# Focal-modulation stage: merging the level-0 and level-2 gated contexts before the transpose and the Wh matmuls

A Trainium2 kernel in raw Bass, reviewed for correctness before it was run.

## The reference

~~~python
import numpy as np
import jax
import jax.numpy as jnp
def _softmax(x, axis=-1):
    return jax.nn.softmax(x, axis=axis)
def _gelu(x):
    return jax.nn.gelu(x, approximate=True)
def _silu(x):
    return jax.nn.silu(x)
def _sigmoid(x):
    return jax.nn.sigmoid(x)
def _layernorm(x, axis=-1, eps=1e-05):
    m = jnp.mean(x, axis=axis, keepdims=True)
    v = jnp.var(x, axis=axis, keepdims=True)
    return (x - m) / jnp.sqrt(v + eps)
def _scatter_add(tgt, idx, src, axis=0):
    return tgt.at[idx].add(src)
def _segment_sum(src, seg, n):
    return jax.ops.segment_sum(src, seg, n)
kernel_name = 'mk_metaformer_d2_conv_nhwc128_r4_4540d4'
def setup_inputs(seed: int=0):
    np.random.seed(seed)
    _w = jnp.asarray
    def _rec_inputs():
        import jax
        import jax.numpy as jnp
        _gk = jax.random.key(seed)
        x = -0.0003482 + 1 * jax.random.normal(jax.random.fold_in(_gk, 1), (16, 24, 24, 32), jnp.float32)
        return x
    x = _rec_inputs()
    def _L0_conv_setup():
        import jax, jax.numpy as jnp
        import numpy as np
        B, H, W, C = (16, 24, 24, 32)
        FOCAL_LEVEL = 3
        FOCAL_WINDOW = 3
        FOCAL_FACTOR = 2
        LN_EPS = 0.001
        def dwconv_same(x, k):
            return jax.lax.conv_general_dilated(x, k, window_strides=(1, 1), padding='SAME', dimension_numbers=('NHWC', 'HWIO', 'NHWC'), feature_group_count=x.shape[-1])
        key = jax.random.key(seed)
        ks = jax.random.split(key, 12)
        s = 0.02
        out_f = 2 * C + (FOCAL_LEVEL + 1)
        inp = {'x': jax.random.normal(ks[0], (B, H, W, C), dtype=jnp.float32), 'Wf': jax.random.normal(ks[1], (C, out_f), dtype=jnp.float32) * s, 'bf': jnp.zeros((out_f,), dtype=jnp.float32), 'Wh': jax.random.normal(ks[2], (C, C), dtype=jnp.float32) * s, 'bh': jnp.zeros((C,), dtype=jnp.float32), 'gamma': jnp.ones((C,), dtype=jnp.float32), 'beta': jnp.zeros((C,), dtype=jnp.float32), 'Wp': jax.random.normal(ks[3], (C, C), dtype=jnp.float32) * s, 'bp': jnp.zeros((C,), dtype=jnp.float32)}
        for l in range(FOCAL_LEVEL):
            kk = FOCAL_FACTOR * l + FOCAL_WINDOW
            inp[f'k{l}'] = jax.random.normal(ks[4 + l], (kk, kk, 1, C), dtype=jnp.float32) * s
        return inp
    _L0_conv_all = _L0_conv_setup()
    _L0_conv_in = {k: v for k, v in _L0_conv_all.items() if k in ('Wf', 'bf', 'k0', 'k1', 'k2', 'Wh', 'bh', 'gamma', 'beta', 'Wp', 'bp')}
    del _L0_conv_all
    def _L0_ffn_setup():
        import jax, jax.numpy as jnp
        import numpy as np
        BN_EPS = 1e-05
        key = jax.random.key(seed)
        k1, k2, k3 = jax.random.split(key, 3)
        B, T, I, H = (16, 512, 32, 32)
        x = jax.random.normal(k1, (B, T, I), dtype=jnp.float32)
        W = jax.random.normal(k2, (H, I), dtype=jnp.float32) * (1.0 / np.sqrt(I))
        V = jnp.linalg.qr(jax.random.normal(k3, (H, H), dtype=jnp.float32))[0]
        gamma = jnp.ones((H,), dtype=jnp.float32)
        beta = jnp.zeros((H,), dtype=jnp.float32)
        return {'x': x, 'W': W, 'V': V, 'gamma': gamma, 'beta': beta}
    _L0_ffn_all = _L0_ffn_setup()
    _L0_ffn_in = {k: v for k, v in _L0_ffn_all.items() if k in ('W', 'V', 'gamma', 'beta')}
    del _L0_ffn_all
    def _L1_conv_setup():
        import jax, jax.numpy as jnp
        from jax import lax
        import numpy as np
        D_MODEL = 32
        D_STATE = 16
        D_CONV = 4
        EXPAND = 2
        D_INNER = EXPAND * D_MODEL
        DT_RANK = (D_MODEL + 15) // 16
        B, H, W = (2, 28, 28)
        def _mamba(x, in_w, conv_w, conv_b, x_w, dt_w, dt_b, A_log, D, out_w):
            Bn, L, _ = x.shape
            xz = x @ in_w.T
            xc, z = jnp.split(xz, 2, axis=-1)
            xt = jnp.transpose(xc, (0, 2, 1))
            xt = lax.conv_general_dilated(xt, conv_w[:, None, :], window_strides=(1,), padding=[(D_CONV - 1, 0)], feature_group_count=D_INNER)
            xt = xt + conv_b[None, :, None]
            xc = jax.nn.silu(jnp.transpose(xt, (0, 2, 1)))
            dbl = xc @ x_w.T
            dt, Bm, Cm = jnp.split(dbl, [DT_RANK, DT_RANK + D_STATE], axis=-1)
            dt = jax.nn.softplus(dt @ dt_w.T + dt_b)
            A = -jnp.exp(A_log)
            dA = jnp.exp(dt[..., None] * A)
            dBx = dt[..., None] * Bm[:, :, None, :] * xc[..., None]
            def step(h, inp):
                dA_t, dBx_t, C_t = inp
                h = dA_t * h + dBx_t
                y = jnp.einsum('bds,bs->bd', h, C_t)
                return (h, y)
            h0 = jnp.zeros((Bn, D_INNER, D_STATE), x.dtype)
            _, ys = lax.scan(step, h0, (jnp.swapaxes(dA, 0, 1), jnp.swapaxes(dBx, 0, 1), jnp.swapaxes(Cm, 0, 1)))
            y = jnp.swapaxes(ys, 0, 1) + xc * D
            y = y * jax.nn.silu(z)
            return y @ out_w.T
        key = jax.random.key(seed)
        ks = jax.random.split(key, 8)
        s = 0.02
        return {'x': jax.random.normal(ks[0], (B, H, W, D_MODEL), jnp.float32), 'in_w': jax.random.normal(ks[1], (2 * D_INNER, D_MODEL), jnp.float32) * s, 'conv_w': jax.random.normal(ks[2], (D_INNER, D_CONV), jnp.float32) * s, 'conv_b': jnp.zeros((D_INNER,), jnp.float32), 'x_w': jax.random.normal(ks[3], (DT_RANK + 2 * D_STATE, D_INNER), jnp.float32) * s, 'dt_w': jax.random.normal(ks[4], (D_INNER, DT_RANK), jnp.float32) * s, 'dt_b': jax.random.normal(ks[5], (D_INNER,), jnp.float32) * 0.1, 'A_log': jnp.tile(jnp.log(jnp.arange(1, D_STATE + 1, dtype=jnp.float32)), (D_INNER, 1)), 'D': jnp.ones((D_INNER,), jnp.float32), 'out_w': jax.random.normal(ks[6], (D_MODEL, D_INNER), jnp.float32) * s}
    _L1_conv_all = _L1_conv_setup()
    _L1_conv_in = {k: v for k, v in _L1_conv_all.items() if k in ('in_w', 'conv_w', 'conv_b', 'x_w', 'dt_w', 'dt_b', 'A_log', 'D', 'out_w')}
    del _L1_conv_all
    def _L1_ffn_setup():
        import jax, jax.numpy as jnp
        import numpy as np
        B, N, D, C, E, K = (8, 2048, 32, 32, 8, 2)
        key = jax.random.key(seed)
        k0, k1, k2 = jax.random.split(key, 3)
        x = jax.random.normal(k0, (B, N, D), dtype=jnp.float32)
        router_w = jax.random.normal(k1, (D, E), dtype=jnp.float32) * 0.05
        router_b = jnp.zeros((E,), dtype=jnp.float32)
        expert_w = jax.random.normal(k2, (E, D, C), dtype=jnp.float32) * (1.0 / np.sqrt(D))
        expert_b = jnp.zeros((E, C), dtype=jnp.float32)
        return {'x': x, 'router_w': router_w, 'router_b': router_b, 'expert_w': expert_w, 'expert_b': expert_b}
    _L1_ffn_all = _L1_ffn_setup()
    _L1_ffn_in = {k: v for k, v in _L1_ffn_all.items() if k in ('router_w', 'router_b', 'expert_w', 'expert_b')}
    del _L1_ffn_all
    return {'x': x, 'L0_conv_Wf': _L0_conv_in['Wf'], 'L0_conv_bf': _L0_conv_in['bf'], 'L0_conv_k0': _L0_conv_in['k0'], 'L0_conv_k1': _L0_conv_in['k1'], 'L0_conv_k2': _L0_conv_in['k2'], 'L0_conv_Wh': _L0_conv_in['Wh'], 'L0_conv_bh': _L0_conv_in['bh'], 'L0_conv_gamma': _L0_conv_in['gamma'], 'L0_conv_beta': _L0_conv_in['beta'], 'L0_conv_Wp': _L0_conv_in['Wp'], 'L0_conv_bp': _L0_conv_in['bp'], 'L0_ffn_W': _L0_ffn_in['W'], 'L0_ffn_V': _L0_ffn_in['V'], 'L0_ffn_gamma': _L0_ffn_in['gamma'], 'L0_ffn_beta': _L0_ffn_in['beta'], 'L1_conv_in_w': _L1_conv_in['in_w'], 'L1_conv_conv_w': _L1_conv_in['conv_w'], 'L1_conv_conv_b': _L1_conv_in['conv_b'], 'L1_conv_x_w': _L1_conv_in['x_w'], 'L1_conv_dt_w': _L1_conv_in['dt_w'], 'L1_conv_dt_b': _L1_conv_in['dt_b'], 'L1_conv_A_log': _L1_conv_in['A_log'], 'L1_conv_D': _L1_conv_in['D'], 'L1_conv_out_w': _L1_conv_in['out_w'], 'L1_ffn_router_w': _L1_ffn_in['router_w'], 'L1_ffn_router_b': _L1_ffn_in['router_b'], 'L1_ffn_expert_w': _L1_ffn_in['expert_w'], 'L1_ffn_expert_b': _L1_ffn_in['expert_b']}
def reference(x, L0_conv_Wf, L0_conv_bf, L0_conv_k0, L0_conv_k1, L0_conv_k2, L0_conv_Wh, L0_conv_bh, L0_conv_gamma, L0_conv_beta, L0_conv_Wp, L0_conv_bp, L0_ffn_W, L0_ffn_V, L0_ffn_gamma, L0_ffn_beta, L1_conv_in_w, L1_conv_conv_w, L1_conv_conv_b, L1_conv_x_w, L1_conv_dt_w, L1_conv_dt_b, L1_conv_A_log, L1_conv_D, L1_conv_out_w, L1_ffn_router_w, L1_ffn_router_b, L1_ffn_expert_w, L1_ffn_expert_b):
    import jax
    import jax.numpy as jnp
    def _L0_conv_ref(x, Wf, bf, k0, k1, k2, Wh, bh, gamma, beta, Wp, bp):
        import jax, jax.numpy as jnp
        import numpy as np
        B, H, W, C = (16, 24, 24, 32)
        FOCAL_LEVEL = 3
        FOCAL_WINDOW = 3
        FOCAL_FACTOR = 2
        LN_EPS = 0.001
        def dwconv_same(x, k):
            return jax.lax.conv_general_dilated(x, k, window_strides=(1, 1), padding='SAME', dimension_numbers=('NHWC', 'HWIO', 'NHWC'), feature_group_count=x.shape[-1])
        gelu = lambda t: jax.nn.gelu(t, approximate=False)
        y = jnp.einsum('bhwc,cd->bhwd', x, Wf) + bf
        q = y[..., :C]
        ctx = y[..., C:2 * C]
        gates = y[..., 2 * C:]
        ctx_all = jnp.zeros_like(ctx)
        for l, k in enumerate((k0, k1, k2)):
            ctx = gelu(dwconv_same(ctx, k))
            ctx_all = ctx_all + ctx * gates[..., l:l + 1]
        ctx_global = gelu(jnp.mean(ctx, axis=(1, 2), keepdims=True))
        ctx_all = ctx_all + ctx_global * gates[..., FOCAL_LEVEL:]
        modulator = jnp.einsum('bhwc,cd->bhwd', ctx_all, Wh) + bh
        x_out = q * modulator
        mu = jnp.mean(x_out, axis=-1, keepdims=True)
        var = jnp.mean(jnp.square(x_out - mu), axis=-1, keepdims=True)
        x_out = (x_out - mu) * jax.lax.rsqrt(var + LN_EPS) * gamma + beta
        x_out = jnp.einsum('bhwc,cd->bhwd', x_out, Wp) + bp
        return x_out
    def _L0_ffn_ref(x, W, V, gamma, beta):
        import jax, jax.numpy as jnp
        import numpy as np
        BN_EPS = 1e-05
        B, T, H = (x.shape[0], x.shape[1], W.shape[0])
        Wx = jnp.einsum('bti,hi->bth', x, W)
        flat = Wx.reshape(B * T, H)
        mean = jnp.mean(flat, axis=0)
        var = jnp.var(flat, axis=0)
        Wx = ((flat - mean) * jax.lax.rsqrt(var + BN_EPS) * gamma + beta).reshape(B, T, H)
        Vt = V.T
        def step(yt, wx_t):
            yt = jax.nn.sigmoid(wx_t + yt @ Vt)
            return (yt, yt)
        y0 = jnp.zeros((B, H), dtype=Wx.dtype)
        _, ys = jax.lax.scan(step, y0, jnp.swapaxes(Wx, 0, 1))
        return jnp.swapaxes(ys, 0, 1)
    def _L1_conv_ref(x, in_w, conv_w, conv_b, x_w, dt_w, dt_b, A_log, D, out_w):
        import jax, jax.numpy as jnp
        from jax import lax
        import numpy as np
        D_MODEL = 32
        D_STATE = 16
        D_CONV = 4
        EXPAND = 2
        D_INNER = EXPAND * D_MODEL
        DT_RANK = (D_MODEL + 15) // 16
        B, H, W = (2, 28, 28)
        def _mamba(x, in_w, conv_w, conv_b, x_w, dt_w, dt_b, A_log, D, out_w):
            Bn, L, _ = x.shape
            xz = x @ in_w.T
            xc, z = jnp.split(xz, 2, axis=-1)
            xt = jnp.transpose(xc, (0, 2, 1))
            xt = lax.conv_general_dilated(xt, conv_w[:, None, :], window_strides=(1,), padding=[(D_CONV - 1, 0)], feature_group_count=D_INNER)
            xt = xt + conv_b[None, :, None]
            xc = jax.nn.silu(jnp.transpose(xt, (0, 2, 1)))
            dbl = xc @ x_w.T
            dt, Bm, Cm = jnp.split(dbl, [DT_RANK, DT_RANK + D_STATE], axis=-1)
            dt = jax.nn.softplus(dt @ dt_w.T + dt_b)
            A = -jnp.exp(A_log)
            dA = jnp.exp(dt[..., None] * A)
            dBx = dt[..., None] * Bm[:, :, None, :] * xc[..., None]
            def step(h, inp):
                dA_t, dBx_t, C_t = inp
                h = dA_t * h + dBx_t
                y = jnp.einsum('bds,bs->bd', h, C_t)
                return (h, y)
            h0 = jnp.zeros((Bn, D_INNER, D_STATE), x.dtype)
            _, ys = lax.scan(step, h0, (jnp.swapaxes(dA, 0, 1), jnp.swapaxes(dBx, 0, 1), jnp.swapaxes(Cm, 0, 1)))
            y = jnp.swapaxes(ys, 0, 1) + xc * D
            y = y * jax.nn.silu(z)
            return y @ out_w.T
        Bn, Hn, Wn, C = x.shape
        x_flat = x.reshape(Bn, Hn * Wn, C)
        params = (in_w, conv_w, conv_b, x_w, dt_w, dt_b, A_log, D, out_w)
        y_fwd = _mamba(x_flat, *params)
        y_bwd = jnp.flip(_mamba(jnp.flip(x_flat, axis=1), *params), axis=1)
        return (y_fwd + y_bwd).reshape(Bn, Hn, Wn, C)
    def _L1_ffn_ref(x, router_w, router_b, expert_w, expert_b):
        import jax, jax.numpy as jnp
        import numpy as np
        B, N, D, C, E, K = (8, 2048, 32, 32, 8, 2)
        router_probs = jax.nn.softmax(x @ router_w + router_b, axis=-1)
        top_p, top_i = jax.lax.top_k(router_probs, K)
        top_p = top_p / jnp.sum(top_p, axis=-1, keepdims=True)
        expert_out = jnp.einsum('bnd,edc->bnec', x, expert_w) + expert_b
        gathered = jnp.take_along_axis(expert_out, top_i[..., None], axis=2)
        return jnp.einsum('bnk,bnkc->bnc', top_p, gathered)
    def _gn(v, G=32, eps=1e-05):
        B_, H_, W_, C_ = v.shape
        g = v.reshape(B_, H_, W_, G, C_ // G)
        m = jnp.mean(g, axis=(1, 2, 4), keepdims=True)
        s = jnp.var(g, axis=(1, 2, 4), keepdims=True)
        return ((g - m) / jnp.sqrt(s + eps)).reshape(v.shape)
    def _ln_c(v, eps=1e-06):
        m = jnp.mean(v, axis=-1, keepdims=True)
        s = jnp.var(v, axis=-1, keepdims=True)
        return (v - m) / jnp.sqrt(s + eps)
    def _ln_t(v, eps=1e-05):
        m = jnp.mean(v, axis=-1, keepdims=True)
        s = jnp.var(v, axis=-1, keepdims=True)
        return (v - m) / jnp.sqrt(s + eps)
    def _to_tokens(v):
        B_, H_, W_, C_ = v.shape
        return v.reshape(B_, H_ * W_, C_)
    def _from_tokens(t, like):
        return t.reshape(like.shape)
    x = x + _L0_conv_ref(_ln_c(x), L0_conv_Wf, L0_conv_bf, L0_conv_k0, L0_conv_k1, L0_conv_k2, L0_conv_Wh, L0_conv_bh, L0_conv_gamma, L0_conv_beta, L0_conv_Wp, L0_conv_bp)
    t = _to_tokens(x)
    t = t + _L0_ffn_ref(_ln_t(t), L0_ffn_W, L0_ffn_V, L0_ffn_gamma, L0_ffn_beta)
    x = _from_tokens(t, x)
    x = x + _L1_conv_ref(_ln_c(x), L1_conv_in_w, L1_conv_conv_w, L1_conv_conv_b, L1_conv_x_w, L1_conv_dt_w, L1_conv_dt_b, L1_conv_A_log, L1_conv_D, L1_conv_out_w)
    t = _to_tokens(x)
    t = t + _L1_ffn_ref(_ln_t(t), L1_ffn_router_w, L1_ffn_router_b, L1_ffn_expert_w, L1_ffn_expert_b)
    x = _from_tokens(t, x)
    return x
_drawn_inputs = setup_inputs
def setup_inputs(seed=0):
    import zlib
    import numpy as np
    out = dict(_drawn_inputs(seed))
    spreads = {'L0_conv_bf': (0.0, 0.1),
     'L0_conv_bh': (0.0, 0.1),
     'L0_conv_gamma': (1.0, 0.2),
     'L0_conv_beta': (0.0, 0.1),
     'L0_conv_bp': (0.0, 0.1),
     'L0_ffn_gamma': (1.0, 0.2),
     'L0_ffn_beta': (0.0, 0.1),
     'L1_conv_conv_b': (0.0, 0.434),
     'L1_conv_D': (1.0, 0.6),
     'L1_ffn_router_b': (0.0, 0.1),
     'L1_ffn_expert_b': (0.0, 0.1)}
    factors = {'L0_conv_k0': 8.0,
     'L0_conv_k1': 25.79,
     'L0_conv_k2': 47.564,
     'L0_conv_Wh': 8.0,
     'L1_conv_in_w': 4.674,
     'L1_conv_conv_w': 8.0,
     'L1_conv_x_w': 8.0,
     'L1_conv_dt_w': 35.673,
     'L1_conv_dt_b': 8.0,
     'L1_conv_A_log': 28.332,
     'L1_conv_out_w': 4.134}
    for name, (base, spread) in spreads.items():
        noise = np.random.default_rng([zlib.crc32(name.encode()), seed]).standard_normal(out[name].shape)
        drawn = base * np.exp(spread * noise) if base else spread * noise
        out[name] = jnp.asarray(drawn.astype(out[name].dtype))
    for name, factor in factors.items():
        out[name] = (out[name] * factor).astype(out[name].dtype)
    return out
~~~

## The kernel before

This version passed the check below.

Parts that the change does not touch are left out, as marked.

~~~python
import numpy as np
import concourse.bass as bass
from concourse import mybir
from contextlib import ExitStack
B, H, W, C = 16, 24, 24, 32
L = H * W
HALF = L // 2
BLOCK = 144
BLOCKS = L // BLOCK
GROUPS = 4
J = B // GROUPS
N = J * L
LEVELS = 3
KS = [3, 5, 7]
KB = C // GROUPS
CP = C // 2
ROWS = GROUPS * H
COLS = 2 * ROWS
TB = CP * COLS
CG = CP + LEVELS
TW_AT = [0, KS[0] * CP * 64, (KS[0] + KS[1]) * CP * 64]
TW_W = TW_AT[2] + KS[2] * CP * 64
CHUNK = 12
CHUNKS = L // CHUNK
WARM = 40
SETS = 2
JS = J // SETS
GROUP = 4
DI, DS, DC = 64, 16, 4
T2 = B * L
DR = 2
NTILES = B * DS
BR = 3 * 2 * DS
EX = 8
BANK = 512
SPAN = 192
SPANS = L // SPAN
RUN = HALF // 32
NT = L // 32 * J
MAIN = [("ident", 128), ("cent", 128), ("msel", 44), ("gavg", 128), ("fw", 128), ("vt", 128),
# ... lines 41 to 43 left out
MOE = [("ew", EX * C), ("bj", J * 128), ("esel", EX * 128)]
FRONT = [("wcg", 2 * CG * GROUPS), ("wq", 128), ("wg3", 128), ("wha", 128), ("whb", 128), ("whu", C), ("wp", 128),
# ... lines 46 to 53 left out
MAIN_AT, MAIN_W = places(MAIN)
FRONT_AT, FRONT_W = places(FRONT)
MOE_AT, MOE_W = places(MOE)
def build_program(nc, x_in, main_in, front_in, rows_in, experts_in, toeplitz_in, out):
    f32, bf16, i32 = mybir.dt.float32, mybir.dt.bfloat16, mybir.dt.int32
    ALU, ACT, AX = mybir.AluOpType, mybir.ActivationFunctionType, mybir.AxisListType
    ctx = ExitStack()
    with ctx:
        def sb(name, shape, dt=f32):
            return ctx.enter_context(nc.sbuf_tensor(name, shape, dt))[:, :]
        def sem(name):
            return ctx.enter_context(nc.semaphore(name))
        PM = sb("main_params", [128, MAIN_W])
        EWB = sb("experts", [128, MOE_W])
        RSEL = sb("row_selectors", [128, BLOCKS * 128])
        IDLE = sb("idle", [128, BANK], bf16)
        STD = sb("std", [128, BLOCK])
        XCW = sb("conv_weights", [128, DC * DI])
        X = sb("residual", [128, N])
        XN = sb("normed", [128, N])
        RING = sb("ring", [128, 8 * L])
        EPS = sb("eps", [128, 3])
        SM = sb("small", [128, 128])
        WDT = sb("w_dt", [128, 128])
        FLAG = sb("flag", [1, 1], i32)
        SEL = sb("selectors", [BR, DS * 128], bf16)
        NEGI = sb("neg_ident", [BR, BR], bf16)
        BCD = nc.dram_tensor("bc_rows", (B, 2, 2, DS, L), f32, kind="Internal").ap()
        BIG = sb("big", [128, 4 * T2])
        PS = ctx.enter_context(nc.psum_tensor("banks", [128, 8, BANK], f32))
        pos = [0]
        def big(cols):
            v = BIG[:, pos[0]:pos[0] + cols]
            pos[0] += cols
            assert pos[0] <= 4 * T2
            return v
        PF = big(FRONT_W)
        TW = big(TW_W)
        CT0 = big(CG * COLS)
        A1, B2, C3 = big(TB), big(TB), big(TB)
        P0, P1, P2 = CT0[:, 0:TB], A1, B2
        P0T, P1T = TW[:, 0:TB], big(TB)
        PADDED = C3
        P2T = P0
        QS = big(N)
        XO = QS
        WPG = big(128)
        YS, GG, GGT, GMASK, GADD = big(128 + GROUPS), big(128), big(128), big(GROUPS * J), big(J)
        pos[0] = 0
        WX = big(N)
        YP = big(J * (L + 1)).rearrange("p (j t) -> p j t", j=J)
        STARTS = big(J * (CHUNKS - 1)).rearrange("p (j c) -> p j c", j=J)
        DIFF = big(J * (CHUNKS - 1)).rearrange("p (j c) -> p j c", j=J)
        SDIAG = big(128)
        pos[0] = 0
        XC = big(T2)
        GZ = big(T2)
        DT = [big(L) for _ in range(3)]
        DDIAG = big(128)
        CT = [big(2 * L) for _ in range(5)]
        BT = [big(L) for _ in range(3)]
        DECAY = [big(L) for _ in range(3)]
        DTX = [big(L) for _ in range(2)]
        SPLIT = [big(L // 2).bitcast(bf16)[0:BR, :] for _ in range(4)]
        STAGE = [big(L)[64:128, :] for _ in range(3)]
        XNR = BIG[:, pos[0]:pos[0] + N]
        TMP = [big(L) for _ in range(2)]
        MORE = big(2 * L)
        pos[0] = 0
        LG, PR, S1, S2, RST, CNT = (big(NT * EX) for _ in range(6))
        MROW, RROW, DROW = big(2 * NT), big(2 * NT), big(2 * NT)
        STD4, STDT = big(SPAN), big(SPAN)
        WT, WB = big(L), big(L)
        XW = [big(GROUPS * HALF) for _ in range(3)]
        YC, YT = ([big(J * HALF) for _ in range(2)] for _ in range(2))
        assert pos[0] <= 2 * T2
        SQ = RING[:, 0:N]
        GLOBAL = RING[:, N:2 * N]
        SLOT_PAIR = ([RING[:, 2 * i * L:2 * (i + 1) * L] for i in range(4)] + [MORE] +
                     [XN[:, 2 * i * L:2 * (i + 1) * L] for i in range(2)])
        PAIRS = len(SLOT_PAIR)
        SLOT = [t[:, i * L:(i + 1) * L] for t in SLOT_PAIR for i in range(2)]
        SLOTS = len(SLOT)
        AEXP, ANEG = SM[:, 0:DS], SM[:, DS:2 * DS]
        BPG = SM[:, 50:51]
        MV, MEX, MEXT = SM[:, 48:50], SM[:, 52:54], SM[:, 54:56]
        NVAR, SDEV, RSD, BSCALE, BSHIFT, BBIAS, NDIFF = (SM[:, 56 + i:57 + i] for i in range(7))
        STATS, SPARE = SM[:, 64:64 + 48], SM[:, 112:128]
        Y_PAIR = 3
        POOL_U = (3, 7, 11, 15)
        V_AFTER, BC_AFTER = 6, 10
        AHEAD, POOL_AHEAD = 2, 4
        PREPARED = 2
        def par(name):
            return PM[:, MAIN_AT[name]]
        def fpar(name):
            return PF[:, FRONT_AT[name]]
        def epar(name):
            return EWB[:, MOE_AT[name]]
        def pair(p, rows=slice(0, 128)):
            return PS[rows, 2 * p:2 * p + 2, 0:HALF]
        def row(p):
            return PS[:, 2 * p:2 * p + 2, :].rearrange("p a c -> p (a c)")[:, 0:L]
        def img(t, j, rows=slice(0, 128)):
            return t[rows, j * L:(j + 1) * L].rearrange("p (a c) -> p a c", a=2)
        def pair_matmul(p, lhsT, rhs, at, rows=slice(0, 128), start=True, stop=True, again=False):
            for a in range(2):
                last = nc.tensor.matmul(PS[rows, 2 * p + a, 0:HALF], lhsT,
                                        rhs[:, bass.ds(at + a * HALF, HALF)], start=start, stop=stop,
                                        skip_group_check=again)
            return last
        x_loaded = [sem(f"x_loaded{a}") for a in range(2)]
        first_loaded = sem("first_loaded")
        main_loaded, front_loaded = sem("main_loaded"), sem("front_loaded")
        rows_loaded, experts_loaded = sem("rows_loaded"), sem("experts_loaded")
        consts_set = sem("consts_set")
        ln_cent, ln_copy, ln_sq, ln_var = sem("ln_cent"), sem("ln_copy"), sem("ln_sq"), sem("ln_var")
        ln_std, ln_rstd, ln_back, ln_out = sem("ln_std"), sem("ln_rstd"), sem("ln_back"), sem("ln_out")
        toeplitz_loaded = [sem(f"toeplitz_loaded{l}") for l in range(LEVELS)]
        pads_zero = sem("pads_zero")
        ctx_mm, ctx_dve, summed_c = sem("ctx_mm"), sem("ctx_dve"), sem("summed_c")
        tap_mm, gelu_set, lin_mm, lin_act, gated = (sem("tap_mm"), sem("gelu_set"), sem("lin_mm"), sem("lin_act"),
                                                    sem("gated"))
        turned_p, sum_mm, glob_set, glob_turned = sem("turned_p"), sem("sum_mm"), sem("glob_set"), sem("glob_turned")
        glob_mask, gadd_mm, gadd_set, glob_added = sem("glob_mask"), sem("gadd_mm"), sem("gadd_set"), sem("glob_added")
        mod_mm, xo_set = sem("mod_mm"), sem("xo_set")
        wpg_set, bp_mm, bp_set = sem("wpg_set"), sem("bp_mm"), sem("bp_set")
        proj_mm, x1_set = sem("proj_mm"), sem("x1_set")
        wx_mm, wx_set, stats_set, stats_mm = sem("wx_mm"), sem("wx_set"), sem("stats_set"), sem("stats_mm")
        bn_step, var_set, sdev_set, sdiag_set = sem("bn_step"), sem("var_set"), sem("sdev_set"), sem("sdiag_set")
        y_zero, banks_open = sem("y_zero"), sem("banks_open")
        driven, rec_mm, rec_y = ([sem(f"{name}{h}") for h in range(SETS)] for name in ("driven", "rec_mm", "rec_y"))
        starts_saved, diff_step, ndiff_set = sem("starts_saved"), sem("diff_step"), sem("ndiff_set")
        count_mm, flag_set = sem("count_mm"), sem("flag_set")
        slow_mm, slow_y, rec_done, x2_set = sem("slow_mm"), sem("slow_y"), sem("rec_done"), sem("x2_set")
        aexp_set, a_set, wdt_mm, wdt_set = sem("aexp_set"), sem("a_set"), sem("wdt_mm"), sem("wdt_set")
        xcw_set, sel_set, turned = sem("xcw_set"), sem("sel_set"), sem("turned")
        conv_mm, xc_set, z_mm, z_set = sem("conv_mm"), sem("xc_set"), sem("z_mm"), sem("z_set")
        v_mm, v_set, bc_mm, staged = sem("v_mm"), sem("v_set"), sem("bc_mm"), sem("staged")
        high_set, rest_mm, middle_set, last_mm, low_set = (sem("high_set"), sem("rest_mm"), sem("middle_set"),
                                                           sem("last_mm"), sem("low_set"))
        rows_stored = [sem(f"rows_stored{i}") for i in range(3)]
        c_loaded = [sem(f"c_loaded{i}") for i in range(5)]
        b_loaded = [sem(f"b_loaded{i}") for i in range(3)]
        sp_step, sp_set, dt_set, dtx_set = sem("sp_step"), sem("sp_set"), sem("dt_set"), sem("dtx_set")
        b_spread, decay_set, u_dve, u_pool, scanned = (sem("b_spread"), sem("decay_set"), sem("u_dve"), sem("u_pool"),
                                                       sem("scanned"))
        weighted, y_added, gated_y = sem("weighted"), sem("y_added"), sem("gated_y")
        out_mm, x3_part, x3_set = sem("out_mm"), sem("x3_part"), sem("x3_set")
        lg_mm, lg_step, lg_sub, lg_exp, lg_second = (sem("lg_mm"), sem("lg_step"), sem("lg_sub"), sem("lg_exp"),
                                                     sem("lg_second"))
        weights_set, turned_w, turned_b = sem("weights_set"), sem("turned_w"), sem("turned_b")
        w_spread, weighed_x, ex_mm = sem("w_spread"), sem("weighed_x"), sem("ex_mm")
        summed_y, turned_y, stored = sem("summed_y"), sem("turned_y"), sem("stored")
        LINEAR = {(0, 1): ("q", 0), (1, 0): ("q", 1), (1, 1): ("global", 0), (2, 0): ("global", 1)}
        LINEARS = list(LINEAR.values())
        def by_pair(t):
            return t.rearrange("p (n m y) -> p n m y", n=CP, y=H)
        def padded(rows, j, a):
            return PADDED.rearrange("p (b y j x) -> p b j y x", b=2, y=H, j=2)[rows, j // 2, j % 2, a * H // 2:(a + 1) * H // 2, 0:W]
        def by_row(t, a):
            return t.rearrange("p (i g y) -> p g y i", i=C, g=GROUPS)[:, :, a * H // 2:(a + 1) * H // 2, :]
        def turned_row(t, a):
            return t.rearrange("p (g y i) -> p g y i", g=GROUPS, y=H)[:, :, a * H // 2:(a + 1) * H // 2, :]
        def half_banks(kh, r):
            return PS[:, 4 * kh + 2 * r:4 * kh + 2 * r + 2, 0:2 * COLS].rearrange("p b (k c) -> p b k c", k=2)
        def half_cols(t, kh, r):
            return t.rearrange("p (h b k r c) -> p h r b k c", h=2, b=2, k=2, r=2)[:, kh, r]
        def offsets(l):
            r = KS[l] // 2
            return sorted(range(-r, r + 1), key=abs)
        POOL_TILES = [n for n in range(NTILES) if n % DS in POOL_U]
        DVE_TILES = [n for n in range(NTILES) if n % DS not in POOL_U]
        USERS = []
# ... lines 228 to 238 left out
        HELD, PLACES, OWNER_AHEAD = [None] * 3, {}, {}
# ... lines 240 to 258 left out
        QUADS = [("conv", 0), ("conv", 1), ("conv", 2), ("rows", 0), ("conv", 3), ("rows", 1),
                 ("conv", 4), ("conv", 5), ("conv", 6), ("conv", 7)] + [("z", u) for u in range(2 * J)]
        QUAD_OF = {user: k % 2 for k, user in enumerate(QUADS)}
# ... lines 262 to 275 left out
        REC_STEPS = list(range(-WARM, CHUNK))
# ... lines 277 to 293 left out
        def keep_warm(times, cols=BANK, bank=2):
            for _ in range(times):
                nc.tensor.matmul(PS[:, bank, 0:cols], IDLE[:, 0:128], IDLE[:, 0:cols], start=True, stop=True)
        def ln_pe(pe, n, src, ready, turn=False, aside=None):
            for a in range(2):
                ready(a)
# ... lines 300 to 330 left out
        def ln_act(act, n, eps):
# ... lines 332 to 336 left out
            nc.scalar.activation(STD, PS[:, 0, 0:BLOCK], ACT.Sqrt, bias=EPS[:, eps:eps + 1]).then_inc(ln_std, 1)
        def ln_dve(dve, n, dst, aside=None, to_padded=False):
            for a in range(2):
                dve.wait_ge(ln_sq, 2 * n + a + 1)
# ... lines 341 to 357 left out
        UNITS = [(a, e) for a in range(2) for e in range(EX)]
        block = ctx.enter_context(nc.Block())
        @block.sync
        def _(sp):
# ... lines 362 to 365 left out
            for l in range(LEVELS):
                part = slice(TW_AT[l], (TW_AT + [TW_W])[l + 1])
                sp.dma_start(TW[:, part], toeplitz_in[:, part]).then_inc(toeplitz_loaded[l], 16)
            sp.dma_start(PM[:, first:], main_in[:, first:]).then_inc(main_loaded, 16)
            sp.dma_start(EWB, experts_in).then_inc(experts_loaded, 16)
# ... lines 371 to 408 left out
        def _(pool):
# ... lines 410 to 417 left out
            def step_sizes(b):
                pool.wait_ge(sp_set, b + 1)
                nc.gpsimd.tensor_tensor(DT[b % 3], DT[b % 3], TMP[b % 2], ALU.add).then_inc(dt_set, 1)
                pool.wait_ge(dt_set, b + 1)
                pool.wait_ge(xc_set, 2 * (b // GROUPS + 1))
# ... lines 423 to 446 left out
        def _(act):
# ... lines 448 to 455 left out
            for l in range(LEVELS):
                for kh in range(2):
                    if (l, kh) in LINEAR:
                        linear_out(LINEAR[l, kh], 1 - kh)
                    act.wait_ge(tap_mm, 2 * l + kh + 1)
                    for r in range(2):
                        nc.scalar.activation(half_cols((A1, B2, C3)[l], kh, r), half_banks(kh, r), ACT.Gelu).then_inc(gelu_set, 1)
            act.wait_ge(sum_mm, 1)
            nc.scalar.activation(GG, PS[:, 7, 320:448], ACT.Gelu, scale=1.0 / L).then_inc(glob_set, 1)
# ... lines 465 to 584 left out
            nc.scalar.activation(DROW[:, 0:NT], MROW[:, NT:2 * NT], ACT.Exp).then_inc(lg_exp, 1)
        @block.vector
        def _(dve):
            nc.vector.memset(IDLE, 0.0).then_inc(consts_set, 1)
            for i, eps in enumerate((1e-6, 1e-3, 1e-5)):
                nc.vector.memset(EPS[:, i:i + 1], eps).then_inc(consts_set, 1)
            dve.wait_ge(pads_zero, 1)
            ln_dve(dve, 0, XN, to_padded=True)
            dve.wait_ge(front_loaded, 16)
            def bring_ctx(a, chans):
                n = slice(chans.start * 2 * GROUPS, chans.stop * 2 * GROUPS)
                width = n.stop - n.start
                dst = CT0.rearrange("p (n b y) -> p n b y", n=CG * 2 * GROUPS, y=3)[:, n, 4 * a:4 * a + 4]
                here = PS[:, 4 * a:4 * a + 4, 0:3 * CG * 2 * GROUPS].rearrange("p b (y n) -> p n b y", y=3)[:, n]
                bias = fpar("bcg")[:, n].unsqueeze(2).unsqueeze(3).to_broadcast([128, width, 4, 3])
                nc.vector.tensor_tensor(dst, here, bias, ALU.add).then_inc(ctx_dve, 1)
            dve.wait_ge(ctx_mm, 1)
            bring_ctx(0, slice(0, CG))
            dve.wait_ge(ctx_mm, 2)
            bring_ctx(1, slice(0, CP // 2))
            bring_ctx(1, slice(CP // 2, CG))
            nc.vector.tensor_scalar(WPG, fpar("wp"), fpar("gamma"), None, ALU.mult).then_inc(wpg_set, 1)
            def gate(l, kh):
                src, dst = (A1, B2, C3)[l], (P0, P1, P2)[l]
                half = slice(kh * TB // 2, (kh + 1) * TB // 2)
                g = CT0[:, (CP + l) * COLS:(CP + l + 1) * COLS]
                dve.wait_ge(ctx_dve, 3)
                dve.wait_ge(gelu_set, 2 * (2 * l + kh + 1))
                nc.vector.tensor_tensor(dst[:, half].rearrange("p (n c) -> p n c", c=COLS),
                                        src[:, half].rearrange("p (n c) -> p n c", c=COLS),
                                        g.unsqueeze(1).to_broadcast([128, CP // 2, COLS]), ALU.mult).then_inc(gated, 1)
            def turn(l, a):
                dve.wait_ge(gated, 2 * l + 2)
                if l == 2:
                    dve.wait_ge(turned_p, 2)
                nc.vector.transpose(turned_row((P0T, P1T, P2T)[l], a), by_row((P0, P1, P2)[l], a)).then_inc(turned_p, 1)
            nc.vector.memset(YS[:, 128:128 + GROUPS], 0.0).then_inc(summed_c, 1)
            def sum_rows(kh):
                dve.wait_ge(gelu_set, 2 * (2 * 2 + kh + 1))
                nc.vector.tensor_reduce(YS[:, 64 * kh:64 * (kh + 1)],
                                        C3[:, kh * TB // 2:(kh + 1) * TB // 2].rearrange("p (i y) -> p i y", y=H),
                                        AX.X, ALU.add).then_inc(summed_c, 1)
            for l in range(LEVELS):
                for kh in range(2):
                    if l == 2:
                        sum_rows(kh)
                    gate(l, kh)
                turn(l, 0)
                if l == 2:
                    dve.wait_ge(glob_set, 1)
                    nc.vector.transpose(GGT.rearrange("p (g x) -> p g x", g=GROUPS),
                                        GG.rearrange("p (i g) -> p g i", g=GROUPS)).then_inc(glob_turned, 1)
                    dve.wait_ge(glob_turned, 1)
                    per_group = GGT.rearrange("p (g x) -> p x g", g=GROUPS)[:, 0:1, :]
                    nc.vector.tensor_tensor(GMASK.rearrange("p (j g) -> p j g", j=J),
                                            per_group.to_broadcast([128, J, GROUPS]),
                                            fpar("jmask").unsqueeze(2).to_broadcast([128, J, GROUPS]), ALU.mult).then_inc(glob_mask, 1)
                turn(l, 1)
            dve.wait_ge(gadd_set, 1)
            dve.wait_ge(lin_act, len(LINEARS))
            for a in range(2):
                dve.wait_ge(mod_mm, a + 1)
                for g in range(GROUPS):
                    here = slice(g * L + a * HALF, g * L + (a + 1) * HALF)
                    nc.vector.scalar_tensor_tensor(out=GLOBAL[:, here], in0=GLOBAL[:, here], scalar=GADD[:, g:g + 1],
                                                   in1=PS[:, 4 * a + g, 0:HALF], op0=ALU.mult, op1=ALU.add).then_inc(glob_added, 1)
                dve.wait_ge(glob_added, GROUPS * (a + 1))
                nc.vector.scalar_tensor_tensor(out=halves(XO, a), in0=halves(GLOBAL, a), scalar=fpar("bh"), in1=halves(QS, a),
                                               op0=ALU.add, op1=ALU.mult).then_inc(xo_set, 1)
            def proj_bias():
                dve.wait_ge(bp_mm, 1)
                nc.vector.tensor_tensor(BPG, PS[:, 1, 0:1], fpar("bp"), ALU.add).then_inc(bp_set, 1)
            ln_dve(dve, 1, XN, proj_bias)
            dve.wait_ge(bp_set, 1)
            for a in range(2):
                dve.wait_ge(proj_mm, a + 1)
                nc.vector.scalar_tensor_tensor(out=halves(X, a), in0=quad(a), scalar=BPG, in1=halves(X, a),
                                               op0=ALU.add, op1=ALU.add).then_inc(x1_set, 1)
            ln_dve(dve, 2, XN)
            nc.vector.memset(YP[:, :, 0:1], 0.0).then_inc(y_zero, 1)
            nc.vector.memset(at_step(YP, -WARM), 0.0).then_inc(y_zero, 1)
            for i in range(2 * J):
# ... lines 667 to 676 left out
            step(nc.vector.scalar_tensor_tensor(out=MEX[:, 1:2], in0=MV[:, 0:1], scalar=MV[:, 0:1], in1=MV[:, 1:2],
                                                op0=ALU.mult, op1=ALU.add))
            dve.wait_ge(stats_mm, 1)
            mean = MEXT[:, 0:1]
# ... lines 681 to 729 left out
            for a in range(2):
                nc.vector.tensor_tensor(halves(X, a), halves(X, a), YP[:, :, 1 + a * HALF:1 + (a + 1) * HALF],
                                        ALU.add).then_inc(x2_set, 1)
            ln_dve(dve, 3, XN)
            for b in range(PREPARED):
                p = 2 * QUAD_OF[("rows", b)]
                dve.wait_ge(v_mm, b + 1)
                nc.vector.tensor_scalar(img(DT[b], 0), pair(p), par("dtb"), None, ALU.add).then_inc(v_set, 1)
                dve.wait_ge(bc_mm, b + 1)
                nc.vector.tensor_copy(img(SPLIT[b], 0, slice(0, 96)), pair(p + 1, slice(0, 96))).then_inc(high_set, 1)
# ... lines 740 to 752 left out
            def scan(n):
                dve.wait_ge(decay_set, n + 1)
                slot, place = SLOT[n % SLOTS], row(place_of(("tile", n)))
                if n in POOL_TILES:
                    dve.wait_ge(u_pool, POOL_TILES.index(n) + 1)
                    nc.vector.tensor_tensor_scan(slot, place, slot, 0.0, ALU.mult, ALU.add).then_inc(scanned, 1)
                else:
                    m = DVE_TILES.index(n)
                    dve.wait_ge(u_dve, m + 1)
                    wait_slot(dve, n)
                    nc.vector.tensor_tensor_scan(slot, DECAY[m % 3], place, 0.0, ALU.mult, ALU.add).then_inc(scanned, 1)
            def gate_image(b):
                dve.wait_ge(y_added, DS * (b + 1))
# ... lines 766 to 778 left out
            for j in range(J):
                for d in range(2):
                    p = 2 * (j % 2) + d
                    dve.wait_ge(out_mm, 2 * j + d + 1)
                    if d == 1:
                        dve.wait_ge(x3_part, j + 1)
                    nc.vector.tensor_tensor(img(X, j), pair(p), img(X, j), ALU.add).then_inc(x3_set if d else x3_part, 1)
            for a in range(2):
                dve.wait_ge(ln_sq, 2 * 4 + a + 1)
# ... lines 788 to 809 left out
            lstep(nc.vector.tensor_tensor(t3(LG), t3(LG), over(rstd), ALU.mult))
            lstep(nc.vector.tensor_tensor(t3(LG), t3(LG), par("rb").unsqueeze(1).to_broadcast([128, NT, EX]), ALU.add))
            lstep(nc.vector.tensor_reduce(m, t3(LG), AX.X, ALU.max))
            nc.vector.tensor_tensor(t3(LG), t3(LG), over(m), ALU.subtract).then_inc(lg_sub, 1)
            dve.wait_ge(lg_sub, 1)
            def first_marked(sel):
                lstep(nc.vector.tensor_tensor_scan(CNT, RST, sel, 0.0, ALU.mult, ALU.add))
                lstep(nc.vector.scalar_tensor_tensor(out=sel, in0=CNT, scalar=1.0, in1=sel,
                                                     op0=ALU.is_equal, op1=ALU.mult))
            lstep(nc.vector.tensor_scalar(S1, LG, 0.0, None, ALU.is_equal))
            first_marked(S1)
            dve.wait_ge(lg_exp, 1)
            lstep(nc.vector.scalar_tensor_tensor(out=LG, in0=S1, scalar=-1e30, in1=LG, op0=ALU.mult, op1=ALU.add))
            nc.vector.tensor_reduce(m2, t3(LG), AX.X, ALU.max).then_inc(lg_second, 1)
            dve.wait_ge(lg_second, 1)
            lstep(nc.vector.tensor_tensor(t3(S2), t3(LG), over(m2), ALU.is_equal))
            first_marked(S2)
            lstep(nc.vector.tensor_tensor(S1, S1, S2, ALU.add))
            lstep(nc.vector.tensor_tensor(PR, S1, PR, ALU.mult))
            dve.wait_ge(lg_exp, 2)
            lstep(nc.vector.tensor_scalar(share, second, 1.0, None, ALU.add))
            lstep(nc.vector.reciprocal(share, share))
            lstep(nc.vector.tensor_tensor(both_scale, share, rstd, ALU.mult))
# ... lines 833 to 842 left out
            def sum_y(a, v):
                js = slice(2 * v, 2 * v + 2)
                dve.wait_ge(ex_mm, EX * (a + 1))
                nc.vector.tensor_tensor(YC[a].rearrange("p (j t) -> p j t", j=J)[:, js, :],
                                        PS[:, 4 + 2 * v:6 + 2 * v, 0:HALF], halves(X, a)[:, js, :],
                                        ALU.add).then_inc(summed_y, 1)
            def turn_y(a, v):
                js = slice(2 * v, 2 * v + 2)
# ... lines 851 to 869 left out
        def _(pe):
# ... lines 871 to 888 left out
            def linear(u, q):
# ... lines 890 to 892 left out
                last.then_inc(lin_mm, 1)
            def conv_block(l, kh, k):
                src = by_pair((CT0[:, 0:TB], A1, B2)[l])
                for i, dy in enumerate(offsets(l)):
                    ys = slice(max(0, -dy), H - max(0, dy))
                    there = slice(ys.start + dy, ys.stop + dy)
                    for r in range(2):
                        rows = slice(64 * r, 64 * (r + 1))
                        for q in range(2):
                            at = TW_AT[l] + 64 * ((dy + KS[l] // 2) * CP + 2 * k + q)
                            dst = PS[64 * q:64 * (q + 1), 4 * kh + 2 * r + k % 4 // 2, k % 2 * COLS:(k % 2 + 1) * COLS]
                            last = nc.tensor.matmul(dst.rearrange("p (m y) -> p m y", y=H)[:, :, ys], TW[rows, at:at + 64],
                                                    src[rows, 2 * k + q, :, there], start=i == 0, stop=i == KS[l] - 1)
                return last
            for l in range(LEVELS):
                pe.wait_ge(toeplitz_loaded[l], 16)
                for kh in range(2):
                    if l == 0:
                        pe.wait_ge(ctx_dve, 2 + kh)
                    else:
                        pe.wait_ge(gelu_set, 2 * (2 * (l - 1) + kh + 1))
                    if l >= 1:
                        pe.wait_ge(lin_act, 2 * (l - 1) + kh + 1)
                    for k in range(4 * kh, 4 * kh + 4):
                        last = conv_block(l, kh, k)
                        if (l, kh) in LINEAR and k % 4 == 2:
                            pe.wait_ge(gelu_set, 2 * (2 * l + kh))
                            linear(LINEAR[l, kh], 1 - kh)
                    last.then_inc(tap_mm, 1)
            def by_j(a, g, src, w, start, stop):
                for j in range(J):
                    last = nc.tensor.matmul(PS[C * j:C * (j + 1), 4 * a + g, 0:HALF], fpar(w)[:, C * j:C * (j + 1)],
                                            turned_row(src, a)[:, g, :, 0:W], start=start, stop=stop, skip_group_check=True)
                return last
            def modulate(a, g):
                by_j(a, g, P0T, "wha", True, False)
                by_j(a, g, P1T, "whb", False, False)
            def finish(a):
                pe.wait_ge(turned_p, 2 * 2 + a + 1)
                for g in range(GROUPS):
                    last = by_j(a, g, P2T, "wha", False, True)
                last.then_inc(mod_mm, 1)
            pe.wait_ge(lin_act, len(LINEARS))
            pe.wait_ge(gelu_set, 2 * (2 * 2 + 1))
            pe.wait_ge(turned_p, 2 * 2)
            for g in range(GROUPS):
                modulate(0, g)
            pe.wait_ge(summed_c, 3)
            nc.tensor.matmul(PS[:, 7, 320:448 + GROUPS], fpar("sumx"), YS, start=True, stop=True).then_inc(sum_mm, 1)
            for g in range(GROUPS):
                if g == GROUPS - 1:
                    pe.wait_ge(glob_set, 1)
                modulate(1, g)
            finish(0)
            pe.wait_ge(glob_mask, 1)
            for j in range(J):
                last = nc.tensor.matmul(PS[C * j:C * (j + 1), 7, 448:448 + GROUPS], fpar("whu"),
                                        GMASK[:, j * GROUPS:(j + 1) * GROUPS], start=False, stop=True, skip_group_check=True)
            last.then_inc(gadd_mm, 1)
            pe.wait_ge(gadd_set, 1)
            finish(1)
            def proj_bias():
                nc.tensor.matmul(PS[:, 1, 0:1], fpar("wp"), fpar("beta"), start=True, stop=True).then_inc(bp_mm, 1)
            pe.wait_ge(main_loaded, 16)
            ln_pe(pe, 1, XO, lambda a: pe.wait_ge(xo_set, a + 1), aside=proj_bias)
            pe.wait_ge(wpg_set, 1)
            for a in range(2):
                pe.wait_ge(ln_out, 2 * 1 + a + 1)
                strips(quad_bank(a), own(WPG), plain(XN, a), True, True).then_inc(proj_mm, 1)
            ln_pe(pe, 2, X, lambda a: pe.wait_ge(x1_set, a + 1), turn=True)
            for a in range(2):
                pe.wait_ge(ln_out, 2 * 2 + a + 1)
                strips(quad_bank(a), own(par("fw")), plain(XN, a), True, True).then_inc(wx_mm, 1)
            pe.wait_ge(wx_set, 1)
            nc.tensor.matmul(PS[:, 1, 0:128], par("xwd")[0:4, :], par("dtw")[0:4, :], start=True, stop=True).then_inc(wdt_mm, 1)
            keep_warm(4)
            pe.wait_ge(bn_step, 3)
            nc.tensor.matmul(PS[:, 0, 0:2], par("gavg"), MEX, start=True, stop=True).then_inc(stats_mm, 1)
            pe.wait_ge(wx_set, 2)
# ... lines 972 to 976 left out
            for q, k in enumerate(REC_STEPS):
                for h in range(SETS):
                    if q % GROUP == 0:
                        pe.wait_ge(driven[h], q // GROUP + 1)
                    if q >= 1:
                        pe.wait_ge(rec_y[h], q)
                    nc.tensor.matmul(step_place(k, h), par("vt"), at_step(YP, k, 0, images_of(h)), start=False, stop=True,
                                     skip_group_check=True).then_inc(rec_mm[h], 1)
                    keep_warm(1, 128)
# ... lines 986 to 989 left out
            with pe.If(moved == 1):
                pe.wait_ge(sdiag_set, 2)
                with pe.Fori(0, CHUNKS - 1) as p:
                    for k in range(CHUNK):
                        pe.wait_ge(slow_y, p * CHUNK + (k + 1))
                        nc.tensor.matmul(slow_bank(k), SDIAG, at_step(WX.rearrange("p (j t) -> p j t", j=J), k),
                                         start=True, stop=False)
                        nc.tensor.matmul(slow_bank(k), par("vt"), at_step(YP, k), start=False, stop=True).then_inc(slow_mm, 1)
            ln_pe(pe, 3, X, lambda a: pe.wait_ge(x2_set, a + 1), turn=True)
            pe.wait_ge(ln_out, 2 * 3 + 2)
# ... lines 1000 to 1025 left out
            def take_high(b, p):
                pe.wait_ge(high_set, b + 1)
                pair_matmul(p, NEGI[:, 0:64], SPLIT[b % 4], 0, slice(0, 64), start=False, again=True).then_inc(rest_mm, 1)
            def take_middle(b, p):
                pe.wait_ge(middle_set, b + 1)
                pair_matmul(p, NEGI[:, 0:32], SPLIT[b % 4], 0, slice(0, 32), start=False, again=True).then_inc(last_mm, 1)
            pe.wait_ge(wdt_set, 1)
            pe.wait_ge(sel_set, 3)
# ... lines 1034 to 1061 left out
            def add_state(n):
                b, s = n // DS, n % DS
                if s == 0:
                    if b >= 1:
                        pe.wait_ge(gated_y, b)
                    pair_matmul(Y_PAIR, DDIAG, XC, b * L, stop=False)
                pe.wait_ge(weighted, n // 2 + 1)
                pair_matmul(Y_PAIR, par("ident"), SLOT[n % SLOTS], 0, start=False, stop=s == DS - 1).then_inc(y_added, 1)
            ADDS = [[-6],[-5],[-4],[-3],[-2],[-1],[0],[1],[2],[3],[4],[5],[6],[7],[8],[9]]
            for n in range(-AHEAD, NTILES + 6):
# ... lines 1072 to 1146 left out
            def biases(a):
                pe.wait_ge(turned_b, 1)
                for j in range(J):
                    nc.tensor.matmul(PS[:, 4 + j, 0:HALF], epar("bj")[:, j * 128:(j + 1) * 128],
                                     WB[:, a * HALF:(a + 1) * HALF], start=False, stop=False)
            pe.wait_ge(experts_loaded, 16)
            pe.wait_ge(turned_w, 1)
# ... lines 1154 to 1162 left out
def lay_out(inputs):
# ... lines 1164 to 1172 left out
    def down(w, times=GROUPS):
        return np.tile(w.reshape(w.shape[0], -1), (times, 1))
# ... lines 1175 to 1190 left out
    put("gavg", np.tile(np.eye(C, dtype=f) / GROUPS, (GROUPS, GROUPS)))
# ... lines 1192 to 1202 left out
    put("wg3", blocks(np.tile(wf[:, 2 * C + 3:], (1, C))))
    put("bq", down(bf[0:C]))
    put("bg3", np.tile(bf[2 * C + 3:].reshape(1, -1), (128, 1)))
    wh = a["L0_conv_Wh"]
    by_bits = wh.reshape(KB, 2, 2, C)
    wha, whb, whu = (np.zeros((2, 2, KB, 2, 2, J, C), f) for _ in range(3))
    jmask = np.zeros((2, 2, KB, 2, 2, J), f)
    for j in range(J):
        j1, j0 = j // 2, j % 2
        wha[:, j0, :, :, j1, j, :] = by_bits.transpose(1, 0, 2, 3)
        whb[:, j0, :, :, j1, j, :] = by_bits.transpose(2, 0, 1, 3)
        jmask[:, j0, :, :, j1, j] = 1.0
    put("wha", wha.reshape(128, 128))
    put("whb", whb.reshape(128, 128))
    put("whu", wha.sum(5).reshape(128, C))
    put("jmask", jmask.reshape(128, J))
    put("sumx", blocks(np.ones((C, C), f)))
# ... lines 1220 to 1243 left out
    put("inwx", np.tile(iw[0:DI].T, (GROUPS, 1)))
    put("inwz", np.tile(iw[DI:].T, (GROUPS, 1)))
    put("convw", np.tile(a["L1_conv_conv_w"].T.reshape(1, DC * DI), (128, 1)))
# ... lines 1247 to 1265 left out
    put("rb", np.tile(a["L1_ffn_router_b"].reshape(1, EX), (128, 1)))
    ew, eb = a["L1_ffn_expert_w"], a["L1_ffn_expert_b"]
    moe = np.zeros((128, MOE_W), f)
    moe[:, MOE_AT["ew"]] = np.tile(ew.transpose(1, 0, 2).reshape(C, EX * C), (GROUPS, 1))
# ... lines 1270 to 1279 left out
def kernel(**inputs):
    import concourse.bacc as bacc
    from concourse.bass_utils import run_bass_kernel_spmd
    nc = bacc.Bacc("TRN2", target_bir_lowering=False, num_devices=1)
    arrays = lay_out(inputs)
    args = [nc.dram_tensor(name, a.shape, mybir.dt.float32, kind="ExternalInput").ap() for name, a in arrays.items()]
    out = nc.dram_tensor("out", (B * L, C), mybir.dt.float32, kind="ExternalOutput").ap()
# ... lines 1287 to 1290 left out
~~~

## The change

The gated contexts of levels 0 and 2 have the same layout and are both multiplied by the weight `wha`. The version therefore adds `P0` into `P2` on the Vector engine, one half at a time, and transposes only `P1` and the sum. This removes two Vector transposes, the `P0T` buffer and one third of the modulation matmuls. A new semaphore `added` orders the sum against the transpose that writes over `P0`, and the `turned_p` thresholds drop by two.

~~~diff
--- before.py
+++ after.py
@@ -91,9 +91,9 @@
         TW = big(TW_W)
         CT0 = big(CG * COLS)
         A1, B2, C3 = big(TB), big(TB), big(TB)
         P0, P1, P2 = CT0[:, 0:TB], A1, B2
-        P0T, P1T = TW[:, 0:TB], big(TB)
+        P1T = big(TB)
         PADDED = C3
         P2T = P0
         QS = big(N)
         XO = QS
@@ -171,8 +171,9 @@
         ln_std, ln_rstd, ln_back, ln_out = sem("ln_std"), sem("ln_rstd"), sem("ln_back"), sem("ln_out")
         toeplitz_loaded = [sem(f"toeplitz_loaded{l}") for l in range(LEVELS)]
         pads_zero = sem("pads_zero")
         ctx_mm, ctx_dve, summed_c = sem("ctx_mm"), sem("ctx_dve"), sem("summed_c")
+        added = sem("added")
         tap_mm, gelu_set, lin_mm, lin_act, gated = (sem("tap_mm"), sem("gelu_set"), sem("lin_mm"), sem("lin_act"),
                                                     sem("gated"))
         turned_p, sum_mm, glob_set, glob_turned = sem("turned_p"), sem("sum_mm"), sem("glob_set"), sem("glob_turned")
         glob_mask, gadd_mm, gadd_set, glob_added = sem("glob_mask"), sem("gadd_mm"), sem("gadd_set"), sem("glob_added")
@@ -615,21 +616,29 @@
                                         g.unsqueeze(1).to_broadcast([128, CP // 2, COLS]), ALU.mult).then_inc(gated, 1)
             def turn(l, a):
                 dve.wait_ge(gated, 2 * l + 2)
                 if l == 2:
-                    dve.wait_ge(turned_p, 2)
-                nc.vector.transpose(turned_row((P0T, P1T, P2T)[l], a), by_row((P0, P1, P2)[l], a)).then_inc(turned_p, 1)
+                    dve.wait_ge(added, 2)
+                nc.vector.transpose(turned_row({1: P1T, 2: P2T}[l], a), by_row((P0, P1, P2)[l], a)).then_inc(turned_p, 1)
             nc.vector.memset(YS[:, 128:128 + GROUPS], 0.0).then_inc(summed_c, 1)
             def sum_rows(kh):
                 dve.wait_ge(gelu_set, 2 * (2 * 2 + kh + 1))
                 nc.vector.tensor_reduce(YS[:, 64 * kh:64 * (kh + 1)],
                                         C3[:, kh * TB // 2:(kh + 1) * TB // 2].rearrange("p (i y) -> p i y", y=H),
                                         AX.X, ALU.add).then_inc(summed_c, 1)
+            def add_first(kh):
+                half = slice(kh * TB // 2, (kh + 1) * TB // 2)
+                dve.wait_ge(gated, 4 + kh + 1)
+                nc.vector.tensor_tensor(P2[:, half], P2[:, half], P0[:, half], ALU.add).then_inc(added, 1)
             for l in range(LEVELS):
                 for kh in range(2):
                     if l == 2:
                         sum_rows(kh)
                     gate(l, kh)
+                    if l == 2:
+                        add_first(kh)
+                if l == 0:
+                    continue
                 turn(l, 0)
                 if l == 2:
                     dve.wait_ge(glob_set, 1)
                     nc.vector.transpose(GGT.rearrange("p (g x) -> p g x", g=GROUPS),
@@ -924,18 +933,17 @@
                     last = nc.tensor.matmul(PS[C * j:C * (j + 1), 4 * a + g, 0:HALF], fpar(w)[:, C * j:C * (j + 1)],
                                             turned_row(src, a)[:, g, :, 0:W], start=start, stop=stop, skip_group_check=True)
                 return last
             def modulate(a, g):
-                by_j(a, g, P0T, "wha", True, False)
-                by_j(a, g, P1T, "whb", False, False)
+                by_j(a, g, P1T, "whb", True, False)
             def finish(a):
-                pe.wait_ge(turned_p, 2 * 2 + a + 1)
+                pe.wait_ge(turned_p, 2 + a + 1)
                 for g in range(GROUPS):
                     last = by_j(a, g, P2T, "wha", False, True)
                 last.then_inc(mod_mm, 1)
             pe.wait_ge(lin_act, len(LINEARS))
             pe.wait_ge(gelu_set, 2 * (2 * 2 + 1))
-            pe.wait_ge(turned_p, 2 * 2)
+            pe.wait_ge(turned_p, 2)
             for g in range(GROUPS):
                 modulate(0, g)
             pe.wait_ge(summed_c, 3)
             nc.tensor.matmul(PS[:, 7, 320:448 + GROUPS], fpar("sumx"), YS, start=True, stop=True).then_inc(sum_mm, 1)
~~~

## The check

The check is the build for the chip, then a run in the instruction-level simulator with its race detector on. The run must end, and the outputs must be finite and agree with the reference within bounds. The ways it can end:

A. it passes
B. a data race: two accesses to the same memory (SBUF, PSUM or DRAM) that nothing orders, a PSUM bank conflict among them
C. a semaphore race: a wait that different increments can meet, or an increment or clear that is not ordered with a wait and can change what the wait sees
D. deadlock or hang: instructions wait on each other for ever, whether the build finds the cycle, the simulator stops, or the run times out
E. NaN or inf turns up in an output or on the way
F. wrong values: finite, but they differ from the reference by more than the check allows
G. a read of memory that was never written or still holds another tile's data, or an access out of bounds
H. the build refuses the kernel: no space, an operand or instruction that the hardware rules do not allow, or a check of the builder such as low-precision accumulation
I. the chip stops the program with an error

## The review, before the run

**Algebra and layout.** In `conv_block` the input half `r` with column block `2*k+q` goes to partition half `q`, and `half_cols` stores it at block `2k+r`. Each level therefore swaps one bit. Levels 0 and 2 have been swapped an odd number of times and level 1 an even number, which agrees with `wha`, `whb`, `wha`. Adding `P0` to `P2` elementwise is right, and fp32 reordering is harmless.

**Counts.**
- `turned_p` now reaches 4: level 1 gives 1 and 2, level 2 gives 3 and 4. PE waits for 2, then `2 + a + 1`, which is 3 and 4. This is consistent.
- `gated` still reaches 6. `add_first(kh)` waits for 5 and 6, after `gate(2, kh)` has been issued.
- `added` reaches 2 and `turn(2, a)` waits for 2.
- No cycle is visible. `turn(2, 0)` precedes the `glob_set` wait, and `sum_mm` needs only `summed_c` 3 and `turned_p` 2.

**PSUM.** `modulate` now opens each bank and quadrant with `by_j(a, g, P1T, "whb", True, False)`, and `finish` accumulates and stops. In bank 7 the `glob_set` wait still keeps `modulate(1, 3)` behind the GELU read of columns 320:448. The `gadd_mm` columns behave as before.

**The sum.** `add_first` reads `P0` and `P2`. The wait `gated >= 4 + kh + 1` covers both producers, since `gated` counts gates in order. PE's conv read of `B2` is finished through `tap_mm` and `gelu_set`. `turn(2, a)` overwrites `P0` (`P2T = P0`) only after `added` is 2, so both reads of `P0` and both writes of `P2` are complete. Both inputs start at partition 0, and every column of `P0` was written by `gate(0, *)`.

**Allocation.** Dropping `P0T` does not move any `big()` view, because it was a slice of `TW`. One more semaphore leaves the count near 130.

**Least trusted place: `A1` between level 0 and level 1 on the Vector engine.**
- `gate(0, kh)` reads `A1[:, half]` as its source.
- `gate(1, kh)` writes the same half, because `P1` is `A1`.
- Before the change, `turn(0, 0)` and `turn(0, 1)` stood between them, and each began with `dve.wait_ge(gated, 2 * l + 2)`. That is `gated >= 2`, so both level-0 gates had completed before `gate(1, 0)` was issued.
- The new `if l == 0: continue` removes both transposes and that wait with them.

What remains in front of `gate(1, 0)` is `ctx_dve >= 3`, long satisfied, and `gelu_set >= 6`. The latter comes from ScalarE after `tap_mm` 3. PE reaches that through `gelu_set >= 2` and `lin_act >= 1`. Nothing visible in that chain waits on `gated`. So the read of `A1` by `gate(0, 0)` and the write by `gate(1, 0)` are related only by Vector program order, and likewise for half 1.

`gate(2, kh)` writing `B2` after `gate(1, kh)` read it remains safe, because `turn(1, *)` still waits for `gated >= 4`.

On the chip this write-after-read should be harmless. The Trainium skill's VectorE page describes a flush between Vector ops and reports stale data only for read-after-write, and here a long GELU wait intervenes. A happens-before detector need not credit that.

The old code gives a hint, if a weak one: `if l == 2: dve.wait_ge(turned_p, 2)` stood for nothing except Vector reads of `P0` by `turn(0, *)` before Vector writes of `P0` by `turn(2, *)`, which `gated >= 6` just ahead of it already covered. That is the same kind of hazard, and it was given its own wait. If the detector treats it as a race, this version fails on `A1`. If it accepts in-order write-after-read on one engine, everything else closes and the version passes.

Chances: A 0.42, B 0.51, C 0.02, D 0.02, E 0.005, F 0.01, G 0.005, H 0.01, I 0.00.

Forecast: B.

## The result

The version failed with a data race.

~~~text
RaceCondition: Single-core race (core 0)
WRITE(big) without proper synchronization with prior op READ(big) which is DVE instruction #17, but this WRITE is only synchronized with DVE instructions through #14.
Prior Instruction I-2704 : DVE TensorTensor wait:S[gelu_set]>=2 out=[dt.float32@big_set+16474:[[36864, 128], [1, 1536]]] in=[dt.float32@big_set+20122:[[36864, 128], [1, 1536]], dt.float32@big_set+19546:[[36864, 128], [0, 8], [1, 192]]] op=AluOpType.mult  update:S[gated]++1
Current Instruction I-2710 : DVE TensorTensor wait:S[gelu_set]>=6 out=[dt.float32@big_set+20122:[[36864, 128], [1, 1536]]] in=[dt.float32@big_set+23194:[[36864, 128], [1, 1536]], dt.float32@big_set+19738:[[36864, 128], [0, 8], [1, 192]]] op=AluOpType.mult  update:S[gated]++1
~~~

## The repair

A later version passed the same check. Against the failing version:

~~~diff
--- before.py
+++ after.py
@@ -603,18 +603,20 @@
             bring_ctx(0, slice(0, CG))
             dve.wait_ge(ctx_mm, 2)
             bring_ctx(1, slice(0, CP // 2))
             bring_ctx(1, slice(CP // 2, CG))
             nc.vector.tensor_scalar(WPG, fpar("wp"), fpar("gamma"), None, ALU.mult).then_inc(wpg_set, 1)
             def gate(l, kh):
                 src, dst = (A1, B2, C3)[l], (P0, P1, P2)[l]
                 half = slice(kh * TB // 2, (kh + 1) * TB // 2)
                 g = CT0[:, (CP + l) * COLS:(CP + l + 1) * COLS]
+                if l == 1:
+                    dve.wait_ge(gated, 2)
                 dve.wait_ge(ctx_dve, 3)
                 dve.wait_ge(gelu_set, 2 * (2 * l + kh + 1))
                 nc.vector.tensor_tensor(dst[:, half].rearrange("p (n c) -> p n c", c=COLS),
                                         src[:, half].rearrange("p (n c) -> p n c", c=COLS),
                                         g.unsqueeze(1).to_broadcast([128, CP // 2, COLS]), ALU.mult).then_inc(gated, 1)
             def turn(l, a):
                 dve.wait_ge(gated, 2 * l + 2)
                 if l == 2:
                     dve.wait_ge(added, 2)
~~~

## Why

**The fault.** `A1` is both the level-0 GELU output and, through `P0, P1, P2 = CT0[:, 0:TB], A1, B2`, the level-1 gated result. `gate(0, kh)` reads a half of it. `gate(1, kh)` overwrites the same half. This is a write after a read on one engine, and the change removed the wait that ordered the two.

In the earlier version the loop ran `turn(0, 0)` and `turn(0, 1)` after the level-0 gates. Each begins with `dve.wait_ge(gated, 2 * l + 2)`, which is `gated >= 2` for `l = 0`. Vector therefore could not issue `gate(1, 0)` until both level-0 gates had signalled completion. That wait was written for the transpose's read of `P0`, but it also protected `A1`. The new `if l == 0: continue` skips both transposes and the wait with them.

**The message against the code.** `CT0` is `CG * COLS` = 19 × 192 = 3648 columns wide.
- The prior op writes at 16474 (`P0`) and reads at 20122 = 16474 + 3648, the start of `A1`. Its gate is at 19546 = 16474 + 16 × 192, which is level 0. With `gelu_set>=2` and 1536 columns, it is `gate(0, 0)`.
- The current op writes at 20122. It reads 23194 = 20122 + 3072, the start of `B2`, with the level-1 gate at 19738. With `gelu_set>=6`, it is `gate(1, 0)`.

The message says the write is synchronized with the Vector engine only through #14 and the read is #17. If these numbers count data instructions, counting back from `gate(0, 0)` gives #16 for the `YS` memset, #15 for `WPG` and #14 for the third `bring_ctx`. That is what `dve.wait_ge(ctx_dve, 3)` covers. The `gelu_set >= 6` chain adds nothing later. It runs back through `tap_mm` 3 to PE, whose newest visible knowledge of Vector is also `ctx_dve` 3. No visible wait in that chain is on `gated`. The numbering itself is an inference, but the addresses fix the two instructions.

**The repair.** The only change is `if l == 1: dve.wait_ge(gated, 2)` in `gate`. The first two increments of `gated` come from `gate(0, 0)` and `gate(0, 1)`, so both reads of `A1` are complete before either half is overwritten. This restores a true completion edge with the same threshold the removed transposes supplied. It is not a mask over the checker. The value 2 is needed by the time of `gate(1, 1)`. For `gate(1, 0)` alone, 1 would name the right half (not run).

**What has nothing to do with it.** The sum in `add_first`, the semaphore `added`, the removal of `P0T`, the lowered `turned_p` thresholds and the new start flag on the `whb` matmuls all stand unchanged in the version that passed. `gate(2, kh)`, which writes `B2` after `gate(1, kh)` read it, needed no repair because `turn(1, *)` still waits for `gated >= 4`.

**Not settled.** The run stopped at the first pair. The second half has the same missing edge by reading, but no message shows it. No chip run is shown.

## On a chip

Probably only the checker objects: the Trainium skill's VectorE page describes a pipeline flush between Vector ops, though it adds that a next op that is not held starts earlier, and reports stale data for a read after a write, not for a write after a read. By the code, another gate also stands between each reader of `A1` and its overwriter, and the overwriter waits for a later GELU. No measurement of this order and no chip run is shown.

## The review in hindsight

The review named the exact pair, the buffer and the deleted wait, and chose the right letter. The deciding step was to ask what a deleted instruction had also been guarding: "The new `if l == 0: continue` removes both transposes and that wait with them." It then listed the waits left in front of `gate(1, 0)`, followed `gelu_set >= 6` back through PE, and found none on `gated`.

The open point was whether the detector accepts write-after-read in program order on one engine, which held B to 0.51. The review's evidence for the detector's rule was weak: the old `if l == 2: dve.wait_ge(turned_p, 2)` named Vector reads of `P0` before Vector writes of it, but `gated >= 6` just ahead of it already ordered them. What could have carried more weight is that the earlier version had an explicit wait or an inherited one at each such reuse the review examined. The other parts of the version that it called safe passed the check in the repaired version, which changes only this wait; its remark about the chip was not tested.

## What to carry to other kernels

When an instruction is removed, list the waits that go with it, and for each ask which later accesses relied on it besides the instruction itself. Where one buffer has two names (`A1` and `P1` here), check the last read under the old name against the first write under the new one. In this simulator's race detector, program order on the Vector engine did not order a write after a read; a wait on the reader's completion semaphore did.
